# A change to a kernel

A Trainium2 kernel in Tile for eight cores. Each change is traced through the code before it is run; then its result is given, and at the end why.

## The inputs

From the reference program:

~~~python
kernel_name = 'mk_seq_preln_d2_jaxref_r8_4d83df'
~~~

The reference program's inputs, by name, type and shape, before any split over the cores:

~~~text
L0_attn_x: bfloat16 [4, 1024, 128]
L0_attn_W: bfloat16 [128, 256]
L0_ffn_Wr: bfloat16 [128, 8]
L0_ffn_br: bfloat16 [8]
L0_ffn_ln_g: bfloat16 [128]
L0_ffn_ln_b: bfloat16 [128]
L0_ffn_W1: bfloat16 [8, 128, 512]
L0_ffn_b1: bfloat16 [8, 512]
L0_ffn_W2: bfloat16 [8, 512, 128]
L0_ffn_b2: bfloat16 [8, 128]
L1_attn_wq: bfloat16 [128, 128]
L1_attn_wk: bfloat16 [128, 128]
L1_attn_wv: bfloat16 [128, 128]
L1_attn_wo: bfloat16 [128, 128]
L1_ffn_router_w: bfloat16 [128, 16]
L1_ffn_router_b: bfloat16 [16]
L1_ffn_w1: bfloat16 [16, 128, 256]
L1_ffn_b1: bfloat16 [16, 256]
L1_ffn_w2: bfloat16 [16, 256, 128]
L1_ffn_b2: bfloat16 [16, 128]
~~~

## The kernel

This version passes the check below.

~~~python
from contextlib import ExitStack
import concourse.bass as bass
import concourse.tile as tile
from concourse import mybir
from concourse.libnrt import (
    TRN2_NUM_CORES_PER_NODE,
    PhysicalAddress,
    get_dma_mask_from_physical,
    logical_to_physical_core_id,
)
from concourse.masks import make_identity
F32 = mybir.dt.float32
BF = mybir.dt.bfloat16
FP = mybir.dt.float16
ACT = mybir.ActivationFunctionType
ALU = mybir.AluOpType
AX = mybir.AxisListType
NODE = TRN2_NUM_CORES_PER_NODE
EPS = 1e-5
SCALE = float(8.0 ** 0.5)
def input_shard_spec():
    return {"L0_attn_x": (("core_a", "core_b"), None, None)}
def _arm_core(arm, rank):
    base = arm.logical - arm.logical % 8
    return logical_to_physical_core_id(base + rank, arm.node_id_4, trn_type="TRN2")
def _masks(src, dsts, widths):
    taken, out = 0, []
    for d, w in zip(dsts, widths):
        free = get_dma_mask_from_physical(src, d) & ~taken
        eng = [e for e in range(16) if free >> e & 1][:w]
        assert len(eng) == w, (src, d, w, hex(free))
        m = sum(1 << e for e in eng)
        taken |= m
        out.append(m)
    return out
def _transfer(phys, mask, sem, src, dst):
    pa = PhysicalAddress.from_phys(phys)
    return bass.RemoteDMATransfer(
        dma_engine_mask=mask,
        srcs=[src],
        dsts=[bass.Dst(dst, rid=pa.rid, pnc=pa.pnc, write_sem=sem)],
    )
def kernel(tc, ins, outs):
    nc = tc.nc
    V, S, T, G = nc.vector, nc.scalar, nc.tensor, nc.gpsimd
    groups = [list(range(8))]
    def after(a, b, why):
        tc.add_manual_dep(a.ins, b.ins.name, mybir.DependencyInfo(mybir.DependencyClass.NoSync, mybir.DependencyReason.DATA),
                          reason=why)
    with (
        tc.sbuf_pool(name="cst", bufs=1) as cst,
        tc.sbuf_pool(name="wk", bufs=1) as wk,
        tc.sbuf_pool(name="rot", bufs=2) as rot,
        tc.psum_pool(name="ps", bufs=2) as ps,
        tc.tile_pool(name="dr", bufs=1, space=bass.MemoryType.DRAM) as dr,
        ExitStack() as stack,
    ):
        zs = ExitStack()
        pz = zs.enter_context(tc.psum_pool(name="pz0", bufs=4))
        KP = [wk.tile([128, 2, 128], FP, name="KP%d" % i) for i in range(2)]
        LP = [wk.tile([128, 256], FP, name="LP%d" % i) for i in range(2)]
        KN = wk.tile([128, 4, 128], FP, name="KN")
        KT = wk.tile([128, 512], FP, name="KT")
        XD = dr.tile([2, 512, 128], F32, name="XD")
        GA = wk.tile([128, 8, 512], BF, name="GA")
        V.memset(GA[:].bitcast(F32), 0.0)
        x = ins["L0_attn_x"][0]
        half = nc.sync.partition_id() % 2
        xf = wk.tile([128, 4, 128], BF, name="xf")
        xo = wk.tile([128, 4, 128], BF, name="xo")
        nc.scalar.dma_start(out=xf[:], in_=x[0:512, :].rearrange("(t p) d -> p t d", p=128))
        nc.sync.dma_start(out=xo[:], in_=x[bass.ds(half * 512, 512), :].rearrange("(t p) d -> p t d", p=128))
        lng = cst.tile([128, 2], BF, name="lng")
        nc.scalar.dma_start(out=lng[:, 0:1], in_=ins["L0_ffn_ln_g"][:, None])
        nc.scalar.dma_start(out=lng[:, 1:2], in_=ins["L0_ffn_ln_b"][:, None])
        w0 = cst.tile([128, 256], BF, name="w0")
        nc.scalar.dma_start(out=w0[:], in_=ins["L0_attn_W"][:, :])
        b1r = cst.tile([8, 512], BF, name="b1r")
        nc.scalar.dma_start(out=b1r[:], in_=ins["L0_ffn_b1"][:, :])
        S.preload_act_table(ACT.Sigmoid)
        ident = cst.tile([128, 128], BF, name="ident")
        identf = cst.tile([128, 128], F32, name="identf")
        make_identity(nc, ident[:])
        make_identity(nc, identf[:])
        identh = cst.tile([128, 128], FP, name="identh")
        V.tensor_copy(identh[:], ident[:])
        nhalf = cst.tile([128, 8], F32, name="nhalf")
        G.memset(nhalf[:], -0.5)
        low = cst.tile([128, 128], BF, name="low")
        G.affine_select(out=low[:], in_=ident[:], pattern=[[0, 128]], compare_op=ALU.not_equal, fill=-1.0, base=-127,
                        channel_multiplier=1)
        sel = cst.tile([8, 8, 128], BF, name="sel")
        V.memset(sel[:], 0.0)
        V.tensor_copy(sel[:, :, 127], ident[0:8, 0:8])
        wr = cst.tile([128, 8], BF, name="wr")
        nc.scalar.dma_start(out=wr[:], in_=ins["L0_ffn_Wr"][:, :])
        br = cst.tile([128, 8], BF, name="br")
        nc.scalar.dma_start(out=br[:], in_=ins["L0_ffn_br"][None, :].to_broadcast([128, 8]))
        b2 = cst.tile([8, 128], BF, name="b2")
        nc.scalar.dma_start(out=b2[:], in_=ins["L0_ffn_b2"][:, :])
        W1 = cst.tile([128, 8, 512], BF, name="W1")
        W2 = cst.tile([128, 8, 4, 128], BF, name="W2")
        for q in range(4):
            e = slice(2 * q, 2 * q + 2)
            nc.sync.dma_start(out=W1[:, e, :], in_=ins["L0_ffn_W1"][e].rearrange("e d f -> d e f"))
        for q in range(4):
            e = slice(2 * q, 2 * q + 2)
            nc.sync.dma_start(out=W2[:, e], in_=ins["L0_ffn_W2"][e].rearrange("e (p c) d -> p e c d", c=4))
        aw = cst.tile([128, 4, 128], BF, name="aw")
        for i, n in enumerate(("wq", "wk", "wv", "wo")):
            nc.sync.dma_start(out=aw[:, i, :], in_=ins["L1_attn_" + n][:, :])
        rw = cst.tile([128, 16], BF, name="rw")
        nc.sync.dma_start(out=rw[:], in_=ins["L1_ffn_router_w"][:, :])
        rb = cst.tile([128, 16], BF, name="rb")
        nc.sync.dma_start(out=rb[:], in_=ins["L1_ffn_router_b"][None, :].to_broadcast([128, 16]))
        c2 = cst.tile([16, 128], BF, name="c2")
        nc.sync.dma_start(out=c2[:], in_=ins["L1_ffn_b2"][:, :])
        X1 = cst.tile([128, 16, 256], BF, name="X1")
        X1h = cst.tile([128, 16, 256], FP, name="X1h")
        X2 = cst.tile([128, 16, 2, 128], BF, name="X2")
        for q in range(4):
            e = slice(4 * q, 4 * q + 4)
            nc.sync.dma_start(out=X1[:, e, :], in_=ins["L1_ffn_w1"][e].rearrange("e d f -> d e f"))
            nc.sync.dma_start(out=X2[:, e], in_=ins["L1_ffn_w2"][e].rearrange("e (p c) d -> p e c d", c=2))
        cc = stack.enter_context(
            tc.collective(replica_groups=groups, shared_outs=[KP[0][:], LP[0][:], KP[1][:], LP[1][:], XD[:], GA[:]], sems=5))
        lngf = cst.tile([128, 1], F32, name="lngf")
        S.copy(lngf[:], lng[:, 0:1])
        Am = cst.tile([128, 128], BF, name="Am")
        S.activation(Am[:, 0:127], low[:, 0:127], ACT.Copy, scale=lngf[:])
        S.copy(Am[:, 127:128], lng[:, 1:2])
        wrc = cst.tile([128, 8], F32, name="wrc")
        X0h = cst.tile([128, 8, 512], FP, name="X0h")
        def fold0(e):
            pw = ps.tile([128, 512], F32, name="y%d" % (e % 2), bufs=1)
            T.matmul(pw[:], lhsT=Am[:], rhs=W1[:, e, :], start=True, stop=False)
            T.matmul(pw[:], lhsT=sel[:, e, :], rhs=b1r[:], start=False, stop=True)
            S.copy(X0h[:, e, :], pw[:])
        def warm(n, lhsT, rhs):
            d = pz.tile([128, 512], F32, name="z")
            return [T.matmul(d[:], lhsT=lhsT, rhs=rhs, start=True, stop=True, skip_group_check=True) for _ in range(n)]
        def stats(src, n):
            st = rot.tile([128, n, 6], F32, name="st%d" % n)
            mv = rot.tile([128, n, 2], F32, name="mv%d" % n, bufs=4)
            for t in range(n):
                V.bn_stats(out=st[:, t, :], in_=src[:, t, :])
            for t in range(n):
                V.bn_aggr(out=mv[:, t, :], in_=st[:, t, :])
            return mv
        pows = []
        def rstd_pool(mv, n):
            t = rot.tile([128, n], F32, name="ve%d" % n)
            r = rot.tile([128, n], F32, name="rp%d" % n, bufs=4)
            V.tensor_scalar(out=t[:], in0=mv[:, :, 1], scalar1=EPS, scalar2=None, op0=ALU.add)
            pows.append(G.tensor_tensor(out=r[:], in0=t[:], in1=nhalf[:, 0:n], op=ALU.pow))
            return r
        def norm(out, src, mv, r, n):
            for t in range(n):
                V.tensor_scalar(out=out[:, t, :], in0=src[:, t, :], scalar1=mv[:, t, 0:1], scalar2=r[:, t:t + 1],
                                op0=ALU.subtract, op1=ALU.mult)
        sig = []
        def gru(src, mid=None):
            mv = stats(src, 4)
            r = rstd_pool(mv, 4)
            xn = rot.tile([128, 4, 128], FP, name="xn")
            norm(xn, src, mv, r, 4)
            pt = ps.tile([128, 512], FP, name="t")
            for t in range(4):
                T.transpose(pt[:, 128 * t:128 * t + 128], xn[:, t, :], identh[:])
            if mid:
                mid()
            xT = rot.tile([128, 512], FP, name="xT")
            V.tensor_copy(xT[:], pt[:])
            hg = [pz.tile([128, 512], F32, name="z") for _ in range(2)]
            for c in range(2):
                T.matmul(hg[c][:], lhsT=w0[:, 128 * c:128 * c + 128], rhs=xT[:], start=True, stop=True)
            sg = rot.tile([128, 2, 512], FP, name="sg")
            for c in range(2):
                S.activation(sg[:, c, :], hg[c][:], ACT.Sigmoid)
            a = rot.tile([128, 512], F32, name="a")
            sig.append(S.activation(a[:], hg[1][:], ACT.Sigmoid, scale=-1.0))
            g = rot.tile([128, 512], FP, name="g1")
            V.scalar_tensor_tensor(out=g[:], in0=hg[0][:], scalar=0.5, in1=sg[:, 0, :], op0=ALU.add, op1=ALU.max)
            b = rot.tile([128, 512], FP, name="b")
            V.tensor_tensor(out=b[:], in0=g[:], in1=sg[:, 1, :], op=ALU.mult)
            return a, b
        PE = tc.manual_schedule(engines={mybir.EngineType.PE})
        PE.__enter__()
        warm(11, ident[:], ident[:, None, :].to_broadcast([128, 4, 128]))
        for e in range(3):
            fold0(e)
        def mid():
            for e in range(3, 5):
                fold0(e)
            warm(2, ident[:], W1[:, 0, :])
        af, bf = gru(xf, mid)
        ao, bo = gru(xo)
        for e in range(5, 7):
            fold0(e)
        cen = cst.tile([128, 128], F32, name="cen")
        G.tensor_scalar(out=cen[:], in0=identf[:], scalar1=1.0 / 128, scalar2=None, op0=ALU.subtract)
        two = cst.tile([128, 2], F32, name="two")
        G.memset(two[:, 0:1], 0.0)
        G.memset(two[:, 1:2], 1.0)
        epsb = cst.tile([128, 2], F32, name="epsb")
        G.memset(epsb[:, 0:1], EPS)
        G.memset(epsb[:, 1:2], EPS * EPS)
        wrf = cst.tile([128, 8], F32, name="wrf")
        G.tensor_copy(wrf[:], wr[:])
        rwf = cst.tile([128, 16], F32, name="rwf")
        G.tensor_copy(rwf[:], rw[:])
        hv = nc.gpsimd.partition_id() % 2
        flag = cst.tile([128, 1], F32, name="flag")
        flagi = G.tensor_copy(flag[:], two[:, bass.ds(hv, 1)])
        for i in pows:
            after(flagi, i, "order")
        pc = ps.tile([128, 8], F32, name="t")
        T.matmul(pc[:], lhsT=cen[:], rhs=wrf[:], start=True, stop=True)
        S.copy(wrc[:], pc[:])
        px = ps.tile([128, 512], BF, name="t")
        for t in range(4):
            T.transpose(px[:, 128 * t:128 * t + 128], xo[:, t, :], ident[:])
        xoT = wk.tile([128, 512], BF, name="xoT")
        S.copy(xoT[:], px[:])
        pc = ps.tile([128, 16], F32, name="t")
        T.matmul(pc[:], lhsT=cen[:], rhs=rwf[:], start=True, stop=True)
        rwc = cst.tile([128, 16], F32, name="rwc")
        S.copy(rwc[:], pc[:])
        fold0(7)
        PE.__exit__(None, None, None)
        hf = wk.tile([128, 512], F32, name="hf")
        V.tensor_tensor_scan(out=hf[:], data0=af[:], data1=bf[:], initial=0.0, op0=ALU.mult, op1=ALU.add)
        cr = wk.tile([128, 1], F32, name="cr")
        V.tensor_tensor(out=cr[:], in0=hf[:, 511:512], in1=flag[:], op=ALU.mult)
        lnexp = S.preload_act_table_set("natural_log_exp_and_others")
        for i in sig:
            after(lnexp, i, "table")
        def ln_act(out, in_, func, **kw):
            i = S.activation(out, in_, func, **kw)
            after(i, lnexp, "table")
            return i
        x1 = wk.tile([128, 4, 128], F32, name="x1")
        x2 = wk.tile([128, 4, 128], F32, name="x2")
        ho = wk.tile([128, 512], F32, name="ho")
        xs = wk.tile([128, 512], F32, name="xs")
        xg = wk.tile([128, 512], FP, name="xg")
        G.memset(xg[:], 1.0)
        xm = [wk.tile([128, 8, 256], FP, name="xm%d" % g) for g in range(2)]
        oT = [wk.tile([8, 256], FP, name="oT%d" % g) for g in range(2)]
        gt = [wk.tile([128, 2], F32, name="gt%d" % g) for g in range(2)]
        xsi = {}
        def pre_ffn0(g):
            c = slice(256 * g, 256 * g + 256)
            tt = slice(2 * g, 2 * g + 2)
            V.tensor_tensor_scan(out=ho[:, c], data0=ao[:, c], data1=bo[:, c],
                                 initial=cr[:] if g == 0 else ho[:, 255:256], op0=ALU.mult, op1=ALU.add)
            ph = ps.tile([128, 2, 128], F32, name="t")
            for t in range(2):
                T.transpose(ph[:, t, :], ho[:, 256 * g + 128 * t:256 * g + 128 * t + 128], identf[:])
            xsi[g] = G.tensor_tensor(out=xs[:, c], in0=ho[:, c], in1=xoT[:, c], op=ALU.add)
            V.tensor_tensor(out=x1[:, tt], in0=ph[:], in1=xo[:, tt], op=ALU.add)
            pr = ps.tile([128, 2, 8], F32, name="t")
            for t in range(2):
                T.matmul(pr[:, t, :], lhsT=xs[:, 256 * g + 128 * t:256 * g + 128 * t + 128], rhs=wrc[:], start=True, stop=True)
            mv = stats(x1[:, tt], 2)
            l0 = rot.tile([128, 2], F32, name="l0")
            ln_act(l0[:], mv[:, :, 1], ACT.Ln, bias=epsb[:, 0:1])
            l1 = rot.tile([128, 2], F32, name="l1")
            ln_act(l1[:], mv[:, :, 1], ACT.Ln, scale=1.0 + EPS, bias=epsb[:, 1:2])
            q = rot.tile([128, 2], F32, name="q")
            ln_act(q[:], l0[:], ACT.Exp, scale=-0.5)
            rr = rot.tile([128, 2], F32, name="rr")
            ln_act(rr[:], l1[:], ACT.Exp, scale=-0.5)
            lg = rot.tile([128, 2, 8], F32, name="lg")
            for t in range(2):
                V.scalar_tensor_tensor(out=lg[:, t, :], in0=pr[:, t, :], scalar=q[:, t:t + 1], in1=br[:],
                                       op0=ALU.mult, op1=ALU.add)
            mx = rot.tile([128, 2], F32, name="mx")
            V.tensor_reduce(out=mx[:], in_=lg[:], axis=AX.X, op=ALU.max)
            oh = rot.tile([128, 2, 8], FP, name="oh")
            V.tensor_tensor(out=oh[:], in0=lg[:], in1=mx[:, :, None].to_broadcast([128, 2, 8]), op=ALU.is_equal)
            xn2 = rot.tile([128, 2, 128], FP, name="xn2")
            norm(xn2, x1[:, tt], mv, rr, 2)
            pt = ps.tile([128, 256], FP, name="t")
            for t in range(2):
                T.transpose(pt[:, 128 * t:128 * t + 128], xn2[:, t, :], identh[:])
            ln_act(xg[0:127, c], pt[0:127, :], ACT.Copy)
            for i in range(2):
                pm = ps.tile([128, 4, 256], FP, name="t")
                for k in range(4):
                    for t in range(2):
                        T.transpose(pm[:, k, 128 * t:128 * t + 128],
                                    oh[:, t, 4 * i + k:4 * i + k + 1].to_broadcast([128, 128]), identh[:])
                V.tensor_tensor(out=xm[g][:, 4 * i:4 * i + 4, :], in0=xg[:, None, c].to_broadcast([128, 4, 256]), in1=pm[:],
                                op=ALU.mult)
            po = ps.tile([8, 256], FP, name="t")
            for t in range(2):
                T.transpose(po[:, 128 * t:128 * t + 128], oh[:, t, :], identh[:])
            ln_act(oT[g][:], po[:], ACT.Copy)
            V.tensor_tensor(out=lg[:], in0=lg[:], in1=mx[:, :, None].to_broadcast([128, 2, 8]), op=ALU.subtract)
            ex = rot.tile([128, 2, 8], F32, name="ex")
            ln_act(ex[:], lg[:], ACT.Exp)
            es = rot.tile([128, 2], F32, name="es")
            V.tensor_reduce(out=es[:], in_=ex[:], axis=AX.X, op=ALU.add)
            V.reciprocal(gt[g][:], es[:])
        def z0(g, e):
            z = [pz.tile([128, 2, 256], F32, name="z") for _ in range(2)]
            for c in range(4):
                T.matmul(z[c // 2][:, c % 2, :], lhsT=X0h[:, e, c::4], rhs=xm[g][:, e, :], start=True, stop=True,
                         skip_group_check=True)
            ha = rot.tile([128, 2, 256], FP, name="ha", bufs=4)
            hb = rot.tile([128, 2, 256], FP, name="hb", bufs=4)
            ln_act(ha[:], z[0][:], ACT.Relu)
            V.tensor_scalar(out=hb[:], in0=z[1][:], scalar1=0.0, scalar2=None, op0=ALU.max)
            return ha, hb
        def y0(g, e, h):
            if e == 0:
                py0.append(ps.tile([128, 2, 128], F32, name="y%d" % g, bufs=1))
            py = py0[g]
            for c in range(4):
                for t in range(2):
                    i = T.matmul(py[:, t, :], lhsT=h[c // 2][:, c % 2, 128 * t:128 * t + 128], rhs=W2[:, e, c, :],
                             start=(e == 0 and c == 0 and t == 0), stop=(e == 7 and c == 3), skip_group_check=True)
                    last0[:] = [i]
            if e == 6:
                for t in range(2):
                    T.matmul(py[:, t, :], lhsT=oT[g][:, 128 * t:128 * t + 128], rhs=b2[:], start=False, stop=False,
                             skip_group_check=True)
        py0, last0 = [], []
        def post_ffn0(g):
            tt = slice(2 * g, 2 * g + 2)
            c = slice(256 * g, 256 * g + 256)
            for t in range(2):
                V.scalar_tensor_tensor(out=x2[:, 2 * g + t, :], in0=py0[g][:, t, :], scalar=gt[g][:, t:t + 1],
                                       in1=x1[:, 2 * g + t, :], op0=ALU.mult, op1=ALU.add)
            mv = stats(x2[:, tt], 2)
            l0 = rot.tile([128, 2], F32, name="l0")
            ln_act(l0[:], mv[:, :, 1], ACT.Ln, bias=epsb[:, 0:1])
            r = rot.tile([128, 2], F32, name="rr")
            ln_act(r[:], l0[:], ACT.Exp, scale=-0.5)
            norm(KN[:, tt], x2[:, tt], mv, r, 2)
            pt = ps.tile([128, 256], FP, name="t")
            for t in range(2):
                T.transpose(pt[:, 128 * t:128 * t + 128], KN[:, 2 * g + t, :], identh[:])
            V.tensor_copy(KT[:, c], pt[:])
            for arm in tc.SwitchCoreId([mybir.EngineType.Pool], n=4 * NODE):
                me, h = arm.pa.phys, arm.logical % 2
                peer = _arm_core(arm, arm.logical % 8 ^ 1)
                m = _masks(me, [peer, peer, peer, me], [4, 4, 4, 4])
                xd = XD[h, c, :].rearrange("(t p) d -> p t d", p=128)
                cc.remote_dma_fused([
                    _transfer(peer, m[0], cc.sems[g].sem, KT[:, c], LP[g][:]),
                    _transfer(peer, m[1], cc.sems[g].sem, KN[:, tt], KP[g][:]),
                    _transfer(peer, m[2], cc.sems[2].sem, x2[:, tt], xd),
                    _transfer(me, m[3], cc.sems[2].sem, x2[:, tt], xd),
                ])
            cc.wait_inc(cc.sems[g], 8, acquire=[KP[g][:], LP[g][:]])
        Mq = wk.tile([128, 128], FP, name="Mq")
        wT = wk.tile([128, 2, 128], BF, name="wT")
        def attn_weights():
            pm = ps.tile([128, 128], F32, name="t")
            T.matmul(pm[:], lhsT=aw[:, 0, :], rhs=aw[:, 1, :], start=True, stop=True)
            ln_act(Mq[:], pm[:], ACT.Copy, scale=1.0 / SCALE)
            pw = ps.tile([128, 2, 128], BF, name="t")
            T.transpose(pw[:, 0, :], aw[:, 2, :], ident[:])
            T.transpose(pw[:, 1, :], aw[:, 3, :], ident[:])
            V.tensor_copy(wT[:], pw[:])
        pre_ffn0(0)
        units = [(g, e) for g in range(2) for e in range(8)]
        h0 = {}
        for i, u in enumerate(units):
            h0[u] = z0(*u)
            if u == (0, 2):
                pre_ffn0(1)
            if i >= 1:
                y0(*units[i - 1], h0[units[i - 1]])
            if u == (0, 4):
                attn_weights()
            if u == (1, 0):
                post_ffn0(0)
        y0(1, 7, h0[1, 7])
        for q in range(4):
            e = slice(4 * q, 4 * q + 4)
            X1b = rot.tile([128, 4, 256], BF, name="X1b")
            nc.sync.dma_start(out=X1b[:], in_=ins["L1_ffn_w1"][e, 127:128, :].rearrange("e o f -> o e f").to_broadcast([128, 4, 256]))
            after(G.tensor_tensor(out=X1h[:, e, :], in0=X1[:, e, :], in1=X1b[:], op=ALU.subtract), xsi[1], "order")
        G.dma_start(out=X1h[127:128], in_=ins["L1_ffn_b1"][None, :, :])
        xh = wk.tile([128, 512], FP, name="xh")
        G.memset(xh[:], 1.0)
        post_ffn0(1)
        cc.wait_inc(cc.sems[2], 16, acquire=[XD[:]])
        R = wk.tile([128, 4, 128], F32, name="R")
        nc.sync.dma_start(out=R[:], in_=XD[:].rearrange("h (e j) d -> (h e) j d", j=8)[:, bass.ds(half * 4, 4), :])
        QT = wk.tile([128, 512], FP, name="QT")
        x3 = wk.tile([128, 4, 128], F32, name="x3")
        x3T = wk.tile([128, 512], F32, name="x3T")
        pr3, px3 = {}, {}
        exps = []
        def query(g):
            c = slice(256 * g, 256 * g + 256)
            pq = ps.tile([128, 256], F32, name="t")
            T.matmul(pq[:], lhsT=Mq[:], rhs=KT[:, c], start=True, stop=True)
            ln_act(QT[:, c], pq[:], ACT.Copy)
        for i in warm(10, identh[:], xm[1][:, 0:2, :].rearrange("p a b -> p (a b)")):
            after(i, last0[0], "warm")
        zs.close()
        pz = stack.enter_context(tc.psum_pool(name="pz1", bufs=2))
        nm1 = wk.tile([128, 4], F32, name="nm1")
        s1 = wk.tile([128, 4], F32, name="s1")
        nm2 = wk.tile([128, 2], F32, name="nm2")
        s2 = wk.tile([128, 2], F32, name="s2")
        al = wk.tile([128, 2], F32, name="al")
        dm = wk.tile([128, 2, 2], F32, name="dm")
        YA = ps.tile([128, 2, 2, 128], F32, name="y0", bufs=1)
        YB = ps.tile([128, 2, 128], F32, name="y1", bufs=1)
        U1, U2 = YA[:, 0], YA[:, 1]
        Us = [wk.tile([128, 2, 128], FP, name="U%d" % g) for g in range(2)]
        last = {}
        sc, P, PT = {}, {}, {}
        def score(t, lo, hi):
            sc[t] = pz.tile([128, 1024], F32, name="z")
            for a, b, k in ((0, 512, KT), (512, 768, LP[0]), (768, 1024, LP[1])):
                if lo <= a and b <= hi:
                    T.matmul(sc[t][:, a:b], lhsT=QT[:, 128 * t:128 * t + 128], rhs=k[:], start=True, stop=True)
        def rowmax(t, hi):
            V.tensor_reduce(out=nm1[:, t:t + 1], in_=sc[t][:, 0:hi], axis=AX.X, op=ALU.max, negate=True)
        def expo(t, hi):
            P[t] = rot.tile([128, 8, 128], FP, name="P")
            exps.append(ln_act(P[t][:].rearrange("p a b -> p (a b)")[:, 0:hi], sc[t][:, 0:hi], ACT.Exp, bias=nm1[:, t:t + 1],
                               accum_out=s1[:, t:t + 1]))
        def flip(t, n):
            out = []
            for i in range(0, n, 4) if n == 8 else (0,):
                pp = ps.tile([128, 8, 128], FP, name="t")
                m = 4 if n == 8 else n
                for k in range(m):
                    T.transpose(pp[:, k, :], P[t][:, i + k, :], identh[:])
                out.append((pp, i, m))
            PT[t] = rot.tile([128, 8, 128], FP, name="PT")
            return out
        def flip4(t, i):
            pp = ps.tile([128, 8, 128], FP, name="t")
            for k in range(4):
                T.transpose(pp[:, k, :], P[t][:, i + k, :], identh[:])
            return pp, i, 4
        def unflip(t, pp, i, m):
            V.tensor_copy(PT[t][:, i:i + m], pp[:, 0:m])
        def values(t, n, out):
            for k in range(n):
                key = KN[:, k, :] if k < 4 else KP[(k - 4) // 2][:, k % 2, :]
                T.matmul(out, lhsT=PT[t][:, k, :], rhs=key, start=(k == 0), stop=(k == n - 1), skip_group_check=True)
        def divide(t):
            ri = rot.tile([128, 1], F32, name="rj")
            V.reciprocal(ri[:], s1[:, t:t + 1])
            V.tensor_scalar(out=Us[1][:, t - 2, :], in0=YB[:, t - 2, :], scalar1=ri[:], scalar2=None, op0=ALU.mult)
        def manual(*e):
            return tc.manual_schedule(engines={getattr(mybir.EngineType, i) for i in e})
        def residual(g):
            px = ps.tile([128, 512], F32, name="y0", bufs=1)
            for t in range(2):
                T.matmul(px[:, 128 * t:128 * t + 128], lhsT=R[:, 2 * g + t, :], rhs=identf[:], start=(t == 0), stop=False,
                         skip_group_check=True)
            px3[g] = px
        def project(g, U):
            pT = ps.tile([128, 256], F32, name="t")
            for t in range(2):
                i = T.matmul(pT[:, 128 * t:128 * t + 128], lhsT=U[:, t, :], rhs=wT[:, 1, :], start=True, stop=True)
            TT = rot.tile([128, 256], FP, name="TT")
            if g == 0:
                exps.append(S.copy(TT[:], pT[:]))
            else:
                V.tensor_copy(TT[:], pT[:])
            yield
            px = px3[g]
            pf = ps.tile([128, 2, 128], F32, name="t")
            T.matmul(pf[:].rearrange("p a b -> p (a b)"), lhsT=wT[:, 0, :], rhs=TT[:], start=True, stop=True)
            for t in range(2):
                T.matmul(px[:, 128 * t:128 * t + 128], lhsT=TT[:, 128 * t:128 * t + 128], rhs=wT[:, 0, :], start=False,
                         stop=True, skip_group_check=True)
            yield
            V.tensor_tensor(out=x3[:, 2 * g:2 * g + 2], in0=pf[:], in1=R[:, 2 * g:2 * g + 2], op=ALU.add)
        E0 = (4, 2)
        CB = [wk.tile([128, 16 - E0[g], 256], FP, name="CB%d" % g) for g in range(2)]
        cT = [wk.tile([16, 256], FP, name="cT%d" % g) for g in range(2)]
        gelu_table = []
        cws = []
        def pre_ffn1(g):
            c = slice(256 * g, 256 * g + 256)
            tt = slice(2 * g, 2 * g + 2)
            mv = stats(x3[:, tt], 2)
            px = px3[g]
            yield
            if g == 0:
                l0 = rot.tile([128, 2], F32, name="l0")
                ln_act(l0[:], mv[:, :, 1], ACT.Ln, bias=epsb[:, 0:1])
                r = rot.tile([128, 2], F32, name="rr")
                exps.append(ln_act(r[:], l0[:], ACT.Exp, scale=-0.5))
            else:
                r = rstd_pool(mv, 2)
                V.tensor_copy(x3T[:, c], px[:, 0:256])
            pr3[g] = px[:, 480:512].rearrange("p (a b) -> p a b", a=2)
            for t in range(2):
                T.matmul(pr3[g][:, t, :], lhsT=x3T[:, 256 * g + 128 * t:256 * g + 128 * t + 128], rhs=rwc[:], start=True,
                         stop=True, skip_group_check=True)
            yield
            xn3 = rot.tile([128, 2, 128], FP, name="xn3")
            norm(xn3, x3[:, tt], mv, r, 2)
            pt = ps.tile([128, 256], FP, name="t")
            for t in range(2):
                T.transpose(pt[:, 128 * t:128 * t + 128], xn3[:, t, :], identh[:])
            yield
            l3 = rot.tile([128, 2, 16], F32, name="l3")
            for t in range(2):
                V.scalar_tensor_tensor(out=l3[:, t, :], in0=pr3[g][:, t, :], scalar=r[:, t:t + 1], in1=rb[:],
                                       op0=ALU.mult, op1=ALU.add)
            m8 = rot.tile([128, 2, 8], F32, name="m8")
            if g == 0:
                V.tensor_copy(xh[0:127, c], pt[0:127, :])
                yield
            for t in range(2):
                V.max(out=m8[:, t, :], in_=l3[:, t, :])
            if g == 1:
                V.tensor_copy(xh[0:127, c], pt[0:127, :])
                yield
            mk = rot.tile([128, 2, 16], F32, name="mk")
            V.tensor_tensor(out=mk[:], in0=l3[:], in1=m8[:, :, 3:4].to_broadcast([128, 2, 16]), op=ALU.is_ge)
            V.tensor_tensor(out=l3[:], in0=l3[:], in1=m8[:, :, 0:1].to_broadcast([128, 2, 16]), op=ALU.subtract)
            yield
            th = rot.tile([128, 2, 16], F32, name="th")
            last["tanh"] = S.activation(th[:], l3[:], ACT.Tanh, scale=0.5)
            after(last["tanh"], gelu_table[0], "table")
            e3 = rot.tile([128, 2, 16], F32, name="e3")
            V.scalar_tensor_tensor(out=e3[:], in0=th[:], scalar=1.0, in1=mk[:], op0=ALU.add, op1=ALU.mult)
            V.tensor_scalar(out=th[:], in0=th[:], scalar1=-1.0, scalar2=1.0, op0=ALU.mult, op1=ALU.add)
            V.reciprocal(th[:], th[:])
            V.tensor_tensor(out=e3[:], in0=e3[:], in1=th[:], op=ALU.mult)
            yield
            s3 = rot.tile([128, 2], F32, name="s3")
            V.tensor_reduce(out=s3[:], in_=e3[:], axis=AX.X, op=ALU.add)
            V.reciprocal(s3[:], s3[:])
            cw = rot.tile([128, 2, 16], F32, name="cw")
            V.tensor_tensor(out=cw[:], in0=e3[:], in1=s3[:, :, None].to_broadcast([128, 2, 16]), op=ALU.mult)
            cws.append(cw)
            yield
            pc = ps.tile([16, 256], F32, name="t")
            for t in range(2):
                T.transpose(pc[:, 128 * t:128 * t + 128], cw[:, t, :], identf[:])
            if g == 0:
                S.copy(cT[g][:], pc[:])
            else:
                yield
                V.tensor_copy(cT[g][:], pc[:])
            a = E0[g] + 4
            CD = dr.tile([16 - a, 256], FP, name="CD%d" % g)
            nc.sync.dma_start(out=CD[:], in_=cT[g][a:16, :])
            for e in range(E0[g], a):
                nc.sync.dma_start(out=CB[g][:, e - E0[g], :], in_=cT[g][e:e + 1, None, :].to_broadcast([1, 128, 256]))
            for i, j in ((a, 8), (8, 12), (12, 16)):
                if i < j:
                    last["CB"] = nc.sync.dma_start(out=CB[g][:, i - E0[g]:j - E0[g], :],
                                                   in_=CD[None, i - a:j - a, :].to_broadcast([128, j - i, 256]))
        def table():
            gelu_table.append(S.preload_act_table_set("gelu_and_others"))
            for i in exps:
                after(gelu_table[0], i, "table")
        def z1(g, u, act=True):
            z = pz.tile([128, 2, 2, 256], F32, name="z")
            for k in range(2):
                for c in range(2):
                    T.matmul(z[:, k, c, :], lhsT=X1h[:, 2 * u + k, c::2], rhs=xh[:, 256 * g:256 * g + 256],
                             start=True, stop=True, skip_group_check=True)
            return gelu1(z) if act else z
        def gelu1(z):
            h = rot.tile([128, 2, 2, 256], FP, name="g", bufs=16)
            i = S.activation(h[:], z[:], ACT.Gelu)
            after(i, gelu_table[0], "table")
            last["gelu"] = i
            return h
        def scale1(g, u, h):
            cb = CB[g][:, 2 * u - E0[g]:2 * u - E0[g] + 2]
            (G if u in ((3, 5, 7), (3,))[g] else V).tensor_tensor(out=h[:], in0=h[:], in1=cb[:, :, None, :].to_broadcast([128, 2, 2, 256]), op=ALU.mult)
            return h
        acc = wk.tile([128, 4, 128], F32, name="acc")
        def add1(g, u, h):
            yu = ps.tile([128, 2, 2, 128], F32, name=("y1", "t")[g], bufs=(1, 2)[g])
            for k in range(2):
                for c in range(2):
                    for t in range(2):
                        T.matmul(yu[:, k, t, :], lhsT=h[:, k, c, 128 * t:128 * t + 128], rhs=X2[:, 2 * u + k, c, :],
                                 start=(k == 0 and c == 0 and t == 0), stop=(c == 1), skip_group_check=True)
            for k in range(2):
                for t in range(2):
                    yield
                    V.scalar_tensor_tensor(out=acc[:, 2 * g + t, :], in0=yu[:, k, t, :],
                                           scalar=cws[g][:, t, 2 * u + k:2 * u + k + 1],
                                           in1=(x3 if u + k == 0 else acc)[:, 2 * g + t, :], op0=ALU.mult, op1=ALU.add)
        def y1(g, u, hc, py):
            for k in range(2):
                for c in range(2):
                    for t in range(2):
                        T.matmul(py[:, t, :], lhsT=hc[:, k, c, 128 * t:128 * t + 128], rhs=X2[:, 2 * u + k, c, :],
                                 start=False, stop=(u == 7 and k == 1 and c == 1), skip_group_check=True)
        def open1(g):
            py = ps.tile([128, 2, 128], F32, name="y%d" % g, bufs=1)
            for t in range(2):
                T.matmul(py[:, t, :], lhsT=cT[g][:, 128 * t:128 * t + 128], rhs=c2[:], start=(t == 0), stop=False,
                         skip_group_check=True)
            return py
        def close1(g, py):
            x4 = rot.tile([128, 2, 128], BF, name="x4")
            V.tensor_tensor(out=x4[:], in0=py[:], in1=acc[:, 2 * g:2 * g + 2], op=ALU.add)
            c = slice(256 * g, 256 * g + 256)
            for arm in tc.SwitchCoreId([mybir.EngineType.Pool], n=4 * NODE):
                rank = arm.logical % 8
                dst = _arm_core(arm, 0)
                m = get_dma_mask_from_physical(arm.pa.phys, dst)
                eng = [e for e in range(16) if m >> e & 1][:8]
                cc.remote_dma_fused([_transfer(dst, sum(1 << e for e in eng), cc.sems[3 + g].sem,
                                               x4[:].rearrange("p a b -> p (a b)"), GA[:, rank, c])])
                if rank == 0:
                    cc.wait_inc(cc.sems[3 + g], 64, acquire=[GA[:]])
            for b in range(4):
                i = (nc.sync if b % 2 == 0 else nc.scalar).dma_start(
                    out=outs[0][b].rearrange("(e h j) d -> e h (j d)", h=2, j=4)[:, :, c], in_=GA[:, 2 * b:2 * b + 2, c])
                if b % 2 == 0:
                    after(i, last["CB"], "queue")
                elif g == 0:
                    after(i, last["gelu"], "queue")
        with manual("PE", "Activation", "DVE"):
            for g in range(2):
                query(g)
            score(0, 0, 768)
            rowmax(0, 768)
            score(1, 0, 768)
            rowmax(1, 768)
            wd = ps.tile([128, 512], F32, name="t")
            for _ in range(5):
                T.matmul(wd[:], lhsT=identh[:], rhs=KT[:], start=True, stop=True, skip_group_check=True)
            expo(0, 768)
            expo(1, 768)
            f0, = flip(0, 6)
            unflip(0, *f0)
            sb = pz.tile([128, 2, 256], F32, name="z")
            for t in range(2):
                T.matmul(sb[:, t, :], lhsT=QT[:, 128 * t:128 * t + 128], rhs=LP[1][:], start=True, stop=True)
            V.tensor_reduce(out=nm2[:], in_=sb[:], axis=AX.X, op=ALU.max, negate=True)
            f1, = flip(1, 6)
            values(0, 6, U1[:, 0, :])
            PB = rot.tile([128, 2, 2, 128], FP, name="P2", bufs=1)
            for t in range(2):
                ln_act(PB[:, t].rearrange("p a b -> p (a b)"), sb[:, t, :], ACT.Exp, bias=nm2[:, t:t + 1],
                       accum_out=s2[:, t:t + 1])
            V.tensor_tensor(out=al[:], in0=nm2[:], in1=nm1[:, 0:2], op=ALU.min)
            V.tensor_tensor(out=dm[:, 0], in0=al[:], in1=nm1[:, 0:2], op=ALU.subtract)
            V.tensor_tensor(out=dm[:, 1], in0=al[:], in1=nm2[:], op=ALU.subtract)
            exps.append(ln_act(dm[:], dm[:], ACT.Exp))
            unflip(1, *f1)
            score(2, 0, 1024)
            pb = ps.tile([128, 2, 2, 128], FP, name="t")
            for t in range(2):
                for k in range(2):
                    T.transpose(pb[:, t, k, :], PB[:, t, k, :], identh[:])
            values(1, 6, U1[:, 1, :])
            ri = rot.tile([128, 2], F32, name="ri")
            sm = rot.tile([128, 2], F32, name="sm")
            V.tensor_tensor(out=ri[:], in0=s1[:, 0:2], in1=dm[:, 0], op=ALU.mult)
            V.tensor_tensor(out=sm[:], in0=s2[:], in1=dm[:, 1], op=ALU.mult)
            PTB = rot.tile([128, 2, 2, 128], FP, name="PT2", bufs=1)
            V.tensor_copy(PTB[:], pb[:])
            for t in range(2):
                for k in range(2):
                    T.matmul(U2[:, t, :], lhsT=PTB[:, t, k, :], rhs=KP[1][:, k, :], start=(k == 0), stop=(k == 1),
                             skip_group_check=True)
            V.tensor_tensor(out=ri[:], in0=ri[:], in1=sm[:], op=ALU.add)
            V.reciprocal(ri[:], ri[:])
            V.tensor_tensor(out=dm[:], in0=dm[:], in1=ri[:, None, :].to_broadcast([128, 2, 2]), op=ALU.mult)
            rowmax(2, 1024)
            us = rot.tile([128, 2, 128], F32, name="us", bufs=1)
            for t in range(2):
                ln_act(us[:, t, :], U2[:, t, :], ACT.Copy, scale=dm[:, 1, t:t + 1])
            score(3, 0, 1024)
            expo(2, 1024)
            for t in range(2):
                V.scalar_tensor_tensor(out=Us[0][:, t, :], in0=U1[:, t, :], scalar=dm[:, 0, t:t + 1], in1=us[:, t, :],
                                       op0=ALU.mult, op1=ALU.add)
            pj = project(0, Us[0])
            next(pj)
            residual(0)
            rowmax(3, 1024)
            next(pj)
            expo(3, 1024)
            f2 = flip(2, 8)
            exps.append(S.copy(x3T[:, 0:256], px3[0][:, 0:256]))
            for _ in pj:
                pass
            for _ in range(3):
                T.matmul(YB[:].rearrange("p a b -> p (a b)"), lhsT=identh[:], rhs=KT[:, 0:256], start=True, stop=True,
                         skip_group_check=True)
            pre = pre_ffn1(0)
            next(pre)
            for f in f2:
                unflip(2, *f)
            next(pre)
            table()
            next(pre)
            PT[3] = rot.tile([128, 8, 128], FP, name="PT")
            f3a = flip4(3, 0)
            next(pre)
            z00 = z1(0, 0, False)
            next(pre)
            unflip(3, *f3a)
            values(2, 8, YB[:, 0, :])
            f3b = flip4(3, 4)
            z01 = z1(0, 1, False)
            divide(2)
            unflip(3, *f3b)
            values(3, 8, YB[:, 1, :])
            residual(1)
            next(pre)
            divide(3)
            next(pre)
        hs = [[], []]
        def take(it, n=99):
            for _ in range(n):
                next(it, None)
        with manual("DVE"):
            hs[0].append(gelu1(z00))
            pj = project(1, Us[1])
            next(pj)
            hs[0].append(gelu1(z01))
            hs[0].append(z1(0, 2))
            take(pj)
            hs[0].append(z1(0, 3))
            pre1 = pre_ffn1(1)
            next(pre1)
            next(pre1)
            take(pre)
            ad = add1(0, 0, hs[0][0])
            next(ad)
            hs[0].append(z1(0, 4))
            take(ad, 2)
            next(pre1)
            hs[0].append(z1(0, 5))
            next(pre1)
            hs[0].append(z1(0, 6))
            next(pre1)
            take(ad)
            next(pre1)
            hs[0].append(z1(0, 7))
            after(last["gelu"], last["tanh"], "order")
            ad = add1(0, 1, hs[0][1])
            next(ad)
            hc = {2: scale1(0, 2, hs[0][2]), 3: scale1(0, 3, hs[0][3])}
            next(pre1)
            next(pre1)
            take(ad, 2)
            take(pre1)
            take(ad)
            for u in range(4):
                hs[1].append(z1(1, u))
            ad = add1(1, 0, hs[1][0])
            next(ad)
            p0 = open1(0)
            hc.update({u: scale1(0, u, hs[0][u]) for u in (5, 7, 4)})
            y1(0, 2, hc[2], p0)
            hs[1].append(z1(1, 4))
            y1(0, 4, hc[4], p0)
            hs[1].append(z1(1, 5))
            y1(0, 3, hc[3], p0)
            hs[1].append(z1(1, 6))
            y1(0, 6, scale1(0, 6, hs[0][6]), p0)
            take(ad)
            hs[1].append(z1(1, 7))
            y1(0, 5, hc[5], p0)
            hd = {u: scale1(1, u, hs[1][u]) for u in (1, 2)}
            y1(0, 7, hc[7], p0)
            close1(0, p0)
            py = open1(1)
            hc = {u: scale1(1, u, hs[1][u]) for u in (3, 4, 5, 6, 7)}
            hc.update(hd)
            for u in (1, 2, 4, 5, 3, 6, 7):
                y1(1, u, hc[u], py)
        close1(1, py)
~~~

## The check

Each version is built for the chip and then run in the instruction-level simulator with its race detector on. The run must end, and the outputs must be finite and agree with the reference within bounds. A version can fail by a data race, a semaphore race, a deadlock, NaN or inf, wrong values, a read of memory that it has not written, or a refusal by the build. The simulator fills memory that was never written with NaN and refuses most reads of bytes that still belong to an earlier tile. Tile gives a tile its slot at its first write; tiles of one tag take their slots in the order in which the code first writes them, while other ready work may be reordered; a deadlock over slots is found when the kernel is built.

## Change 1, to the kernel above

~~~diff
--- before.py
+++ after.py
@@ -346,7 +346,7 @@
             for arm in tc.SwitchCoreId([mybir.EngineType.Pool], n=4 * NODE):
                 me, h = arm.pa.phys, arm.logical % 2
                 peer = _arm_core(arm, arm.logical % 8 ^ 1)
-                m = _masks(me, [peer, peer, peer, me], [4, 4, 4, 4])
+                m = _masks(me, [peer, peer, peer, me], [8, 4, 2, 2])
                 xd = XD[h, c, :].rearrange("(t p) d -> p t d", p=128)
                 cc.remote_dma_fused([
                     _transfer(peer, m[0], cc.sems[g].sem, KT[:, c], LP[g][:]),
@@ -619,10 +619,9 @@
                                                x4[:].rearrange("p a b -> p (a b)"), GA[:, rank, c])])
                 if rank == 0:
                     cc.wait_inc(cc.sems[3 + g], 64, acquire=[GA[:]])
-            for b in range(4):
-                i = (nc.sync if b % 2 == 0 else nc.scalar).dma_start(
-                    out=outs[0][b].rearrange("(e h j) d -> e h (j d)", h=2, j=4)[:, :, c], in_=GA[:, 2 * b:2 * b + 2, c])
-                if b % 2 == 0:
+            for k, q in enumerate((nc.sync, nc.scalar)):
+                i = q.dma_start(out=outs[0].rearrange("b (e h j) d -> e h b (j d)", h=2, j=4)[:, k, :, c], in_=GA[:, k::2, c])
+                if k == 0:
                     after(i, last["CB"], "queue")
                 elif g == 0:
                     after(i, last["gelu"], "queue")
~~~

### Trace

1. The diff has two hunks.
   - Hunk 1, in `post_ffn0`: the engine widths of the four fused remote transfers go from `[4, 4, 4, 4]` to `[8, 4, 2, 2]`. It touches masks `m[0]`..`m[3]`, semaphores `cc.sems[0]`, `cc.sems[1]`, `cc.sems[2]`, and buffers `LP`, `KP`, `XD`.
   - Hunk 2, in `close1`: four output DMAs over `b` become two over `k`, with a strided rank slice `GA[:, k::2, c]`. The manual edges on `last["CB"]` and `last["gelu"]` are kept.

2. Masks. `_masks` clears taken engines and asserts `len(eng) == w`. The widths sum to 16 as before, but the peer's share rises from 12 engines to 14, and the transfer to `me` falls from 4 to 2. `get_dma_mask_from_physical` is not printed, so whether the peer mask offers 14 engines cannot be read here. No finding rests on it.

3. What does one transfer add to its semaphore? The constants of the passing code settle this.
   - In `close1`, eight ranks each send one transfer on `[:8]` engines, and the wait is 64, so 8 per transfer.
   - In `post_ffn0`, two 4-engine transfers from the peer meet `cc.wait_inc(cc.sems[g], 8`, so 4 per transfer.
   - `cc.sems[2]` receives two 4-engine transfers in each of two groups: 4 * 4 = 16, the printed wait.
   
   All three fit one increment per engine in the mask and no fixed amount per transfer. The Trainium skill's DMA page describes the same mechanism for local DMAs: each participating engine posts its own +1 after its data, and only the full count means that all has landed.

4. Do the counts still match on `cc.sems[g]`? For g = 0, the peer's KT transfer now adds 8 and its KN transfer adds 4, making 12. The wait line is unchanged: `cc.wait_inc(cc.sems[g], 8, acquire=[KP[g][:], LP[g][:]])`. Twelve increments from separate engines, with no order among them, can supply the 8. One set is all eight of KT; another is four of KN with four of KT. The remaining four may arrive after the wait. Group g = 1 on `cc.sems[1]` behaves the same way. The skill warns that intermediate semaphore values do not identify which bytes have landed.

5. What data lies behind that wait? `score` reads `LP[0]` as its moving operand, and `values` reads `KP[(k - 4) // 2]`. With eight KT increments, none of `KP[0]` need have arrived; with four KN increments, half of KT's shares into `LP[0]` may be missing. A data race therefore follows from the same short wait, but its readers run later than the wait itself.

6. `cc.sems[2]`. Per group the peer adds 2 through its `m[2]` and the core adds 2 to itself through `m[3]`, so 4. Groups 0 and 1 give 8. The line `cc.wait_inc(cc.sems[2], 16, acquire=[XD[:]])` needs 16, and no other transfer names `cc.sems[2]`. This wait can never be met: the DMA filling `R` would not start, and `residual(0)` would not follow. That is a certain hang, standing in Pool's program after the waits on `cc.sems[0]` and `cc.sems[1]`.

7. Output indices in hunk 2. The old trip b = 0 reads GA ranks 0, 1 and writes h = 0, 1; b = 3 reads ranks 6, 7. In the new form, k = 0 takes ranks 0, 2, 4, 6 and k = 1 takes 1, 3, 5, 7, so position b is rank 2b + k, and the destination `[:, k, :, c]` is h = k at batch b. Both sides are [128, 4, 256]: 128 values of e, four batches, and 256 of 512 columns. The group `(j d)` is contiguous, so the last dim has step one. The partition is dim 0 of the GA side. The mapping is the same.

8. Order in hunk 2. Both DMAs read GA after `cc.wait_inc(cc.sems[3 + g], 64, acquire=[GA[:]])`, whose eight senders of eight engines are untouched. The two write disjoint h values. `i` is bound on each trip, so the `after` edges stay legal. This hunk closes clean.

9. Weighing. Both wait faults come from widths changed without their counts. The hang on `cc.sems[2]` is certain if execution goes on that far. The ambiguous wait is also present on every schedule, because 12 unordered increments face a wait of 8, and Pool meets it at g = 0, well before the wait for 16. A race detector should object there first, with the hang as the close alternative and the data race on `KP`/`LP` behind both. The forecast is a semaphore race on `cc.sems[0]`.

Verdict before the run: it fails with a semaphore race (chance of passing: 3 in 100).

### Result

The version failed with a semaphore race.

~~~text
concourse.bass_interp.WorkerRaceCondition: Worker process crashed during simulation: 1 (exit code 1)
Worker 1 raised bass_rust.SemaphoreRace: PE (I-4306) waits for semaphore $101 collective_0_88 >= 8, which can be met by core 1 (I-702) (incremented it to 8) and also by core 1 (I-702) (incremented it to 8), core 1 (I-702) (incremented it to 12): on hardware the wait may pass after either.
~~~

## Trying a fix

Step 4 found this. Semaphore `collective_0_88`, reaching 8 and then 12, is a `cc.sems[g]` fed by widths 8 and 4 against a count of 8; PE is the waiting reader. A repair declares 12 there and 8 on `cc.sems[2]`, keeping the new widths.

~~~diff
--- before.py
+++ after.py
@@ -355,5 +355,5 @@
                     _transfer(me, m[3], cc.sems[2].sem, x2[:, tt], xd),
                 ])
-            cc.wait_inc(cc.sems[g], 8, acquire=[KP[g][:], LP[g][:]])
+            cc.wait_inc(cc.sems[g], 12, acquire=[KP[g][:], LP[g][:]])
         Mq = wk.tile([128, 128], FP, name="Mq")
         wT = wk.tile([128, 2, 128], BF, name="wT")
@@ -389,5 +389,5 @@
         G.memset(xh[:], 1.0)
         post_ffn0(1)
-        cc.wait_inc(cc.sems[2], 16, acquire=[XD[:]])
+        cc.wait_inc(cc.sems[2], 8, acquire=[XD[:]])
         R = wk.tile([128, 4, 128], F32, name="R")
         nc.sync.dma_start(out=R[:], in_=XD[:].rearrange("h (e j) d -> (h e) j d", j=8)[:, bass.ds(half * 4, 4), :])
~~~

With 12 declared, a reader of `LP[g]` or `KP[g]` needs every increment of both transfers. On `cc.sems[2]`, 2 from the peer and 2 from the core itself, over two groups, give exactly 8. The masks already built, since the failing run reached the simulator. What remains is a fault in the regrouped output DMAs that the early stop could have hidden; their index mapping and their wait for 64 hold, so that risk is small. Chance of passing: 93 in 100.

The patched version passed the check.

The pass confirms both counts together; neither edit, nor hunk 2 of the change, was run alone, the hang on `cc.sems[2]` never showed, and the patched version was not run on a chip. The patch cures the faults and gives up no part of the change. The waits cover exactly what is sent.

## Why change 1 failed

An announced count must be one that the increments sent can reach, and it must cover every increment that nothing else orders: the declaration holds later users of the acquired buffers for that count and for no increment beyond it. An increment beyond it, ordered neither after the wait nor after those it counted, races. Before the change, widths of 4 gave exactly 8 and 16. The first rule covers `cc.sems[2]`: a count above the sum is never met.

On a chip this harms too: the message says the wait may pass after either, PE would then read buffers with a third of the increments missing, and 16 never arrives (not run).

The trace in hindsight. Step 4 decided it, with its sum of unordered increments against a smaller count.

Step 6 is false in "standing in Pool's program after the waits": `cc.wait_inc` here executes nothing on Pool; the count of 16 holds the DMA that reads `XD`. Step 9 is false in "Pool meets it at g = 0": PE (I-4306) holds the wait. Step 5 ends on the same picture of a wait apart from its readers; the readers' own engine carries the wait.

The arithmetic of step 6, 8 against 16, stands, and the patched version announces 8. Its pass agrees with step 3's one per engine. Step 2's doubt about 14 engines is settled: the build got through. Hunk 2 of the change, closed in steps 7 and 8, remains in the patched version.

To carry over. When a change alters the engine masks of remote transfers, add up the engines per semaphore over all senders and groups, and compare each sum with the count announced for it: a count below the sum lets readers pass early unless the increments beyond it are ordered after the wait or after those it counted, and a count above the sum is never met.
